# A change to a kernel

A Trainium2 kernel in raw Bass. Each change is traced through the code before it is run; then its result is given, and at the end why.

## The inputs

The reference program's inputs, by name, type and shape:

~~~text
x: float32 [3125, 128]
src: int32 [53125]
dst: int32 [53125]
edge_attr_128: float32 [53125, 128]
edge_type_3: int32 [53125]
edge_weight: float32 [53125]
L0_gnn_W1: float32 [128, 32]
L0_gnn_b1: float32 [32]
L0_gnn_W2: float32 [32, 64]
L0_gnn_b2: float32 [64]
L0_gnn_W3: float32 [64, 128]
L0_gnn_b3: float32 [128]
L1_gnn_w1: float32 [128, 128]
L1_gnn_w2: float32 [128, 128]
L1_gnn_w3: float32 [128, 128]
L1_gnn_w4: float32 [128, 128]
L1_gnn_w5: float32 [128, 128]
L1_gnn_w6: float32 [128, 128]
L1_gnn_mlp_w1: float32 [128, 256]
L1_gnn_mlp_b1: float32 [256]
L1_gnn_mlp_w2: float32 [256, 128]
L1_gnn_mlp_b2: float32 [128]
L1_gnn_gamma: float32 [128]
L1_gnn_beta: float32 [128]
L2_gnn_W: float32 [128, 128]
L2_gnn_b: float32 [128]
L2_gnn_a1: float32 [1]
L2_gnn_gamma: float32 [128]
L2_gnn_beta: float32 [128]
L2_gnn_a2: float32 [1]
L3_gnn_weight: float32 [3, 128, 128]
~~~

## The kernel

This version passes the check below. Parts that the changes do not touch are left out, as marked.

~~~python
import concourse.bass as bass
from concourse import mybir
from contextlib import ExitStack
FP32 = mybir.dt.float32
BF16 = mybir.dt.bfloat16
I32 = mybir.dt.int32
ALU = mybir.AluOpType
ACT = mybir.ActivationFunctionType
AX = mybir.AxisListType
P = 125
GRP = 5
CUT = 3
PARTS = ((0, CUT), (CUT, GRP))
# ... lines 14 to 17 left out
def build(nc, t, out, last_layer=4):
    N, D = t["x"].shape
    E = t["src"].shape[0]
    NT = N // P
    ET = E // P
    GR = ET // GRP
    GE = GRP * P
    BL = E // P
    LB = ET // GRP
# ... lines 27 to 33 left out
    with ctx:
        def sb(name, shape, dt=FP32):
            return ctx.enter_context(nc.sbuf_tensor(name, shape, dt))
        def dram(name, shape, dt=FP32):
            return nc.dram_tensor(name, shape, dt, kind="Internal").ap()
        sems = {}
        def sem(name):
            if name not in sems:
                sems[name] = ctx.enter_context(nc.semaphore(name))
            return sems[name]
        keep_d = dram("keep_d", (E,), BF16)
        reset_d = dram("reset_d", (E + 1,), BF16)
        deg_d = dram("deg_d", (E, 1))
        table = [dram("table1", (N, D1)), dram("table2", (N, D1)), dram("table3", (N, D2)), None,
# ... lines 48 to 59 stand in the diff
        last_edge = sb("last_edge", [P, NT], I32)
        block_row = sb("block_row", [P, NT], I32)
        occupied = sb("occupied", [P, NT])
# ... lines 63 to 69 left out
        w_e3 = sb("w_e3", [D, D])
        w_e5 = sb("w_e5", [D, D])
# ... lines 72 to 81 left out
        own = sb("own", [P, NT, D])
# ... lines 83 to 85 left out
        small = sb("small", [128, 8, NT])
        tmp2n = tmp2[0:P, :].rearrange("p (i d) -> p i d", d=D)
        def ends(d):
            return arena[:, 0:NT * d].rearrange("p (i d) -> p i d", d=d)
        rows = sb("rows", [P, GRP, D])
# ... lines 91 to 97 stand in the diff
        run_m = sb("run_m", [D, 1 + GE])
        logit = sb("logit", [D, GE])
        fall = sb("fall", [D, GE])
        alpha = sb("alpha", [D, GE])
        beta = sb("beta", [D, GE])
        betax = sb("betax", [D, GE])
        eT = sb("eT", [D, GE])
        uT = sb("uT", [D, GE])
        rows_out = sb("rows_out", [P, GRP * 2 * D])
        PS = ctx.enter_context(nc.psum_tensor("PS", [128, 8 * BANK], FP32))
        def bank(b, p, n, at=0):
            return PS[0:p, b * BANK + at:b * BANK + at + n]
        def tiles(dr, p=P):
            return dr.rearrange("(i p) d -> p i d", p=p)
        ctx.enter_context(nc.allow_non_contiguous_dma(reason="index lists and columns of weights, once"))
        block = ctx.enter_context(nc.Block())
        GCN = {0: (D1, table[0], srcT), 1: (D1, table[1], srcT), 2: (D2, table[2], srcT),
               4: (D, table[4], srcT), 5: (D, table[5], relT)}
        ORDER = {0: 0, 1: 1, 2: 2, 4: 3, 5: 4}
        @block.gpsimd
# ... lines 118 to 123 stand in the diff
            nc.gpsimd.iota(block_row[:, :], [[P, NT]], base=0, channel_multiplier=1).then_inc(sem("node_numbers"), 1)
            eng.wait_ge(sem("ident_cleared"), 1)
            nc.gpsimd.affine_select(out=ident[:, :], in_=ident[:, :], compare_op=ALU.not_equal, fill=1.0,
                                    base=0, pattern=[[-1, 128]], channel_multiplier=1).then_inc(sem("const_ready"), 1)
            eng.wait_ge(sem("block_row_ready"), 1)
            dst_blocks = t["dst"].rearrange("(b l) -> b l", l=BL)
            arena_i = arena[:, :].bitcast(I32)
            for i in range(NT):
                eng.indirect_dma_start(out=arena_i[:, i * BL:(i + 1) * BL], out_offset=None, in_=dst_blocks,
                                       in_offset=bass.IndirectOffsetOnAxis(ap=block_row[:, i:i + 1], axis=0)
                                       ).then_inc(sem("block_landed"), 16)
            eng.wait_ge(sem("last_edge_ready"), 1)
            eng.wait_ge(sem("deg_stored"), 16)
            for i in range(NT):
                eng.indirect_dma_start(out=small[0:P, 0, i:i + 1], out_offset=None, in_=deg_d,
                                       in_offset=bass.IndirectOffsetOnAxis(ap=last_edge[:, i:i + 1], axis=0)
                                       ).then_inc(sem("deg_landed"), 16)
            def gather(dst_ap, tab, index):
                return eng.indirect_dma_start(out=dst_ap, out_offset=None, in_=tab,
                                              in_offset=bass.IndirectOffsetOnAxis(ap=index, axis=0))
            def gather_pass(k):
                d, tab, index = GCN[k]
                base = ORDER[k] * GR
                staged = ORDER[k] * (GR + 1) * GRP
                eng.wait_ge(sem(f"table_stored{k}"), 16)
                for b in range(GRP):
                    eng.wait_ge(sem("idx_staged"), staged + b + 1)
                    if base:
                        eng.wait_ge(sem("rows_turned"), (base - 1) * GRP + (b + 1))
                    gather(rows[:, b, 0:d], tab, idx[:, b:b + 1]).then_inc(sem(f"rows_landed{b}"), 16)
                with nc.gpsimd.Fori(1, GR, 1) as g:
                    for b in range(GRP):
                        eng.wait_ge(sem("idx_staged"), g * GRP + (staged + b + 1))
                        nc.gpsimd.nop(nofuse=True)
                        eng.wait_ge(sem("rows_turned"), (g + (base - 1)) * GRP + (b + 1))
                        nc.gpsimd.nop(nofuse=True)
                        gather(rows[:, b, 0:d], tab, idx[:, b:b + 1]).then_inc(sem(f"rows_landed{b}"), 16)
            def fetch_ends(k):
                w = WIDTH[k]
                eng.wait_ge(sem(f"sums_stored{k}"), 1)
# ... lines 164 to 181 stand in the diff
                    for part in range(2):
                        part_gathers(g, part, False)
            for k in range(3):
# ... lines 185 to 193 left out
        def _(eng):
            arrive = sem("edge_lists_landed")
            for n, name in enumerate(("src", "dst", "edge_type_3", "edge_weight")):
# ... lines 197 to 199 left out
                eng.dma_start(view.rearrange("r (j p) -> r j p", j=GRP),
                              t[name].rearrange("(j r p) -> r j p", j=GRP, p=P)).then_inc(arrive, 16)
            blk = sem("blocks_landed")
            own_i = own[:, :, :].rearrange("p i d -> p (i d)").bitcast(I32)
            eng.dma_start(own_i[:, 0:BL], t["dst"].rearrange("(p l) -> p l", l=BL)).then_inc(blk, 16)
            eng.dma_start(own_i[1:P, BL:BL + 1], t["dst"].rearrange("(p l) -> p l", l=BL)[0:P - 1, BL - 1:BL]).then_inc(blk, 16)
            eng.dma_start(own_i[0:1, BL:BL + 1], t["dst"].rearrange("(a n) -> a n", a=1)[:, 0:1]).then_inc(blk, 16)
            eng.dma_start(own[:, :, :].rearrange("p i d -> p (i d)")[:, 2 * BL:3 * BL],
                          t["edge_weight"].rearrange("(p l) -> p l", l=BL)).then_inc(blk, 16)
            own_r = own_i[0:1, 3 * BL:3 * BL + 3 * P].rearrange("a (c p) -> a c p", c=3)
# ... lines 210 to 215 stand in the diff
                loads.append((att_w[:, c, :], t["L1_gnn_" + n]))
            loads += [(w_e3[:, :], t["L1_gnn_w3"]), (w_e5[:, :], t["L1_gnn_w5"]), (mlp1[:, :], t["L1_gnn_mlp_w1"]),
# ... lines 218 to 228 left out
            for dst_ap, src_ap in loads:
                eng.dma_start(dst_ap, src_ap).then_inc(wl, 16)
# ... lines 231 to 233 left out
            eng.dma_start(reset_v[:, 0:E].rearrange("a (p l) -> (a p) l", l=BL), reset_blocks(own)).then_inc(sem("keep_stored"), 16)
            eng.dma_start(reset_v[:, E:E + 1], reset_blocks(own)[0:1, 0:1]).then_inc(sem("keep_stored"), 16)
# ... lines 236 to 238 left out
            eng.wait_ge(sem("carry_row_ready"), 1)
            eng.dma_start(small[0:P, 1, 0:1], carry_row(own)).then_inc(sem("carry_landed"), 16)
# ... lines 241 to 246 stand in the diff
                    src_ap = reset_v[:, bass.ds(g * GE + (a * P + 1), (b - a) * P)]
# ... lines 248 to 283 stand in the diff
            for k, w in ((0, D1), (1, D1), (2, D2)):
# ... lines 285 to 294 stand in the diff
            if last_layer >= 4:
                tab = table[5].rearrange("(r i p) d -> p i r d", p=P, r=NREL)
# ... lines 297 to 302 left out
                eng.sem_inc(sem("table_stored5"), 16)
                stream(5)
            eng.wait_ge(sem("out_ready"), 1)
            eng.dma_start(tiles(out), x[:, :, :]).then_inc(sem("out_stored"), 16)
            eng.wait_ge(sem("out_stored"), 16)
        @block.tensor
        def _(pe):
            count = {"groups": 0, "turned": 0}
            pe.wait_ge(sem("const_ready"), 1)
            for n in range(4):
                pe.wait_ge(sem("lists_float"), n + 1)
                for j in range(GRP):
                    ins = nc.tensor.transpose(bank(n, P, LB, j * LB), list_f(tmp, tmp2, n)[0:LB, j * P:(j + 1) * P], ident[0:LB, 0:LB])
                ins.then_inc(sem("lists_turned"), 1)
            pe.wait_ge(sem("block_rows_float"), 1)
            nc.tensor.matmul(bank(4, P, P), ones[0:1, 0:P], small_row(x6), start=True, stop=True).then_inc(sem("block_first_spread"), 1)
            def to_channels(src, d, ready, value=1):
                pe.wait_ge(sem(ready), value)
                for a in range(0, NT, 4):
# ... lines 322 to 324 left out
                    for i in range(a, min(a + 4, NT)):
                        ins = nc.tensor.transpose(bank(n % 2, d, P, (i - a) * P), src[:, i, 0:d], ident[0:P, 0:P])
# ... lines 327 to 329 left out
            def node_product(w, width, k, per_bank):
                for j, a in enumerate(range(0, NT, per_bank)):
# ... lines 332 to 335 left out
                    for i in range(a, min(a + per_bank, NT)):
                        ins = nc.tensor.matmul(bank(2 + n % 6, P, width, (i - a) * width), xT[0:k, i * P:(i + 1) * P],
                                               w, start=True, stop=True)
                    ins.then_inc(sem("products_ready"), 1)
                    count["groups"] += 1
            def gcn_pass(k):
                d = WIDTH[k]
                base = ORDER[k] * GR
                def forward(g, part, first):
                    a, b = PARTS[part]
                    if not first:
                        pe.wait_ge(sem("scanned"), (g + (base - 1)) * 2 + (part + 1))
                    for i in range(a, b):
                        pe.wait_ge(sem("rows_weighted"), (g + base) * GRP + (i + 1))
                        if d < 128:
                            nc.tensor.nop(nofuse=True)
                        nc.tensor.transpose(bank(part, d, P, (i - a) * P), rows[:, i, 0:d], ident[0:P, 0:P]
                                            ).then_inc(sem("rows_turned"), 1)
                def back(g, part):
                    a, b = PARTS[part]
                    pe.wait_ge(sem("scanned"), (g + base) * 2 + (part + 1))
                    if d < 128:
                        nc.tensor.nop(nofuse=True)
                    for i in range(a, b):
                        ins = nc.tensor.transpose(bank(2 + part, P, d, (i - a) * d), run_s[0:d, i * P:(i + 1) * P], ident[0:d, 0:d])
                    ins.then_inc(sem("sums_turned"), 1)
                forward(0, 0, base == 0)
                forward(0, 1, base == 0)
                with nc.tensor.Fori(0, GR - 1, 1) as g:
                    for part in range(2):
                        pe.wait_ge(sem("rows_out_filled"), (g + base) * 2 + (part + 1))
                        back(g, part)
                        forward(g + 1, part, False)
                for part in range(2):
# ... lines 370 to 378 stand in the diff
                    for i in range(a, b):
                        ins = nc.tensor.transpose(bank(0, D, P, (i - a) * P), e_rows[:, i, :], ident[0:P, 0:P])
                    ins.then_inc(sem("e_turned"), 1)
# ... lines 382 to 401 stand in the diff
                    pe.wait_ge(sem("att_scanned"), g * 2 + (part + 1))
                    pe.wait_ge(sem("att_rows_out_filled"), g * 2 + (part + 1))
                    for i in range(a, b):
# ... lines 405 to 416 stand in the diff
            pe.wait_ge(sem("lists_copied"), 4)
            pe.wait_ge(sem("weights_landed"), 16 * WEIGHT_LOADS)
# ... lines 419 to 427 left out
            to_channels(tmp, D2, "conv3_input")
            node_product(w3[:, :], D, D2, BANK // D)
# ... lines 430 to 436 stand in the diff
                hid = 0
                for a in range(0, NT, 4):
# ... lines 439 to 441 left out
                    for h in range(HD // 128):
                        ins = nc.tensor.matmul(bank(h, 128, m), mlp1[:, h * 128:(h + 1) * 128], xT[:, a * P:a * P + m],
                                               start=True, stop=True)
                        ins.then_inc(sem("hidden_ready"), 1)
# ... lines 446 to 449 left out
                    for i in range(a, min(a + 4, NT)):
                        for h in range(HD // 128):
                            ins = nc.tensor.matmul(bank(2 + n % 6, P, D, (i - a) * D), hidden(eT, uT, h)[:, (i - a) * P:(i - a + 1) * P],
                                                   mlp2[:, h, :], start=(h == 0), stop=(h == HD // 128 - 1))
                    ins.then_inc(sem("products_ready"), 1)
                    count["groups"] += 1
            if last_layer >= 3:
# ... lines 457 to 468 left out
                for a in range(0, NT, 4):
                    n = count["groups"]
                    pe.wait_ge(sem("products_taken"), n - 5)
                    for i in range(a, min(a + 4, NT)):
                        ins = nc.tensor.transpose(bank(2 + n % 6, P, D, (i - a) * D), tmp2[:, i * P:(i + 1) * P], ident[:, :])
# ... lines 474 to 481 left out
        def _(act):
            count = {"turned": 0, "groups": 0, "steps": 0}
            def done(ins):
                count["steps"] += 1
                ins.then_inc(sem("scalar_steps"), 1)
                act.wait_ge(sem("scalar_steps"), count["steps"])
            def copy_channels(d):
                for a in range(0, NT, 4):
# ... lines 490 to 492 left out
                    nc.scalar.activation(xT[0:d, a * P:a * P + m], bank(n % 2, d, m), ACT.Copy).then_inc(sem("channels_copied"), 1)
                    count["turned"] += 1
            def gcn_pass(k):
                d = WIDTH[k]
                base = ORDER[k] * GR
                def weigh(g, part):
                    a, b = PARTS[part]
                    for i in range(a, b):
                        act.wait_ge(sem(f"rows_landed{i}"), (g + (base + 1)) * 16)
                        nc.scalar.activation(rows[:, i, 0:d], rows[:, i, 0:d], ACT.Copy,
                                             scale=weightT[:, bass.ds(g * GRP + i, 1)]).then_inc(sem("rows_weighted"), 1)
                def empty(g, part):
                    a, b = PARTS[part]
                    act.wait_ge(sem("sums_turned"), (g + base) * 2 + (part + 1))
                    nc.scalar.activation(rows_out[:, a * d:b * d], bank(2 + part, P, (b - a) * d), ACT.Copy
# ... lines 508 to 514 stand in the diff
                    act.wait_ge(sem("rows_out_free"), g + (base + 1))
                    for part in range(2):
                        empty(g, part)
                        weigh(g + 1, part)
                act.wait_ge(sem("rows_out_free"), GR + base)
                for part in range(2):
                    empty(GR - 1, part)
            def attention_pass():
                def forward(g, part):
                    a, b = PARTS[part]
                    n = (b - a) * P
                    cols = slice(a * P, b * P)
                    act.wait_ge(sem("e_turned"), g * 2 + (part + 1))
                    nc.scalar.activation(eT[:, cols], bank(0, D, n), ACT.Copy).then_inc(sem("att_e_copied"), 1)
                    act.wait_ge(sem("att_u_turned"), g * 2 + (part + 1))
                    nc.scalar.activation(uT[:, cols], bank(1, D, n), ACT.Copy).then_inc(sem("att_u_copied"), 1)
                def exps(g, part):
                    a, b = PARTS[part]
                    cols = slice(a * P, b * P)
                    c = g * 2 + part
                    act.wait_ge(sem("att_falls_made"), c + 1)
                    nc.scalar.activation(beta[:, cols], fall[:, cols], ACT.Relu)
                    nc.scalar.activation(alpha[:, cols], fall[:, cols], ACT.Relu, scale=-1.0).then_inc(sem("att_clipped"), 1)
# ... lines 538 to 569 stand in the diff
                act.wait_ge(sem("norm_variance"), n + 1)
                nc.scalar.activation(small[0:P, 3, :], small[0:P, 2, :], ACT.Sqrt).then_inc(sem("norm_roots"), 1)
            copy_channels(D)
            act.wait_ge(sem("deg_clamped"), 1)
            nc.scalar.activation(small[0:P, 3, :], small[0:P, 2, :], ACT.Sqrt).then_inc(sem("deg_roots"), 1)
            gcn_pass(0)
            act.wait_ge(sem("elu_input"), 1)
            nc.scalar.activation(tmp2n[:, :, 0:D1], tmp2n[:, :, 0:D1], ACT.Exp).then_inc(sem("elu_exp"), 1)
# ... lines 578 to 580 left out
            nc.scalar.activation(tmp2n[:, :, 0:D2], tmp2n[:, :, 0:D2], ACT.Exp).then_inc(sem("elu_exp"), 1)
# ... lines 582 to 584 left out
            if last_layer >= 2:
                copy_channels(D)
                for i in range(NT):
# ... lines 588 to 593 left out
                    nc.scalar.activation(x6[:, i, :], bank(b, P, D, 3 * D), ACT.Copy).then_inc(sem("products_taken"), 1)
# ... lines 595 to 620 left out
        def _(dve):
            V = nc.vector
            count = {"steps": 0, "groups": 0, "norms": 0}
            def done(ins):
                count["steps"] += 1
                ins.then_inc(sem("vector_steps"), 1)
                dve.wait_ge(sem("vector_steps"), count["steps"])
                return ins
# ... lines 629 to 632 left out
            for n in range(2):
                V.tensor_copy(list_f(tmp, tmp2, n)[0:LB, :], lists_i[:, n * GE:(n + 1) * GE]).then_inc(sem("lists_float"), 1)
            dve.wait_ge(sem("lists_float"), 1)
            V.scalar_tensor_tensor(list_f(tmp, tmp2, 2)[0:LB, :], lists_i[:, 2 * GE:3 * GE], float(N), list_f(tmp, tmp2, 0)[0:LB, :],
                                   ALU.mult, ALU.add).then_inc(sem("lists_float"), 1)
            V.tensor_copy(list_f(tmp, tmp2, 3)[0:LB, :], tmp2[0:LB, 3 * GE:4 * GE]).then_inc(sem("lists_float"), 1)
# ... lines 639 to 648 left out
            dve.sem_inc(sem("keep_ready"), 1)
            rr = own_i[0:1, 3 * BL:3 * BL + 3 * P].rearrange("a (c p) -> a c p", c=3)
            done(V.tensor_copy(small_row(x6), rr[:, 0, :]))
            dve.sem_inc(sem("block_rows_float"), 1)
            sumw = run_w(own)
            done(V.memset(own_f[:, 5 * BL:5 * BL + 1], 0.0))
            done(V.tensor_tensor_scan(sumw, keep_f, own_f[:, 2 * BL:3 * BL], 0.0, ALU.mult, ALU.add))
# ... lines 656 to 662 stand in the diff
            cmp = x6[:, :, 0:P]
            xfirst = small_bc(x6)
            bc_first = bank(4, P, P)
            done(V.tensor_tensor(cmp_buf(arena), bc_first[:, None, :].to_broadcast([P, NT, P]),
                                 node_id[:, :, None].to_broadcast([P, NT, P]), ALU.is_le))
            done(V.tensor_reduce(small[0:P, 4, :], cmp_buf(arena), AX.X, ALU.add))
            done(V.tensor_scalar(small[0:P, 4, :], small[0:P, 4, :], -1.0, 0.0, ALU.add, ALU.max))
            done(V.tensor_copy(block_row[:, :], small[0:P, 4, :]))
            dve.sem_inc(sem("block_row_ready"), 1)
# ... lines 672 to 682 left out
            dve.sem_inc(sem("carry_row_ready"), 1)
# ... lines 684 to 688 left out
            dve.sem_inc(sem("degree_ready"), 1)
            dve.wait_ge(sem("block_landed"), 16 * NT)
            arena_i = arena[:, :].bitcast(I32)
            junk = tmp2[0:P, 0:BL]
            for i in range(NT):
                done(V.tensor_scalar(junk, arena_i[:, i * BL:(i + 1) * BL], node_id[:, i:i + 1], 0.0, ALU.is_le, ALU.add,
                                     accum_out=small[0:P, 5, i:i + 1]))
                done(V.tensor_scalar(junk, arena_i[:, i * BL:(i + 1) * BL], node_id[:, i:i + 1], 0.0, ALU.is_equal, ALU.add,
# ... lines 697 to 702 stand in the diff
            dve.wait_ge(sem("deg_landed"), 16 * NT)
            done(V.tensor_tensor(small[0:P, 0, :], small[0:P, 0, :], occupied[:, :], ALU.mult))
            done(V.tensor_scalar(small[0:P, 0, :], small[0:P, 0, :], 1.0, None, ALU.add))
            done(V.tensor_scalar(small[0:P, 2, :], small[0:P, 0, :], 1e-30, None, ALU.max))
            dve.sem_inc(sem("deg_clamped"), 1)
# ... lines 708 to 724 left out
            def gcn_pass(k):
                d = WIDTH[k]
                base = ORDER[k] * GR
                kbase = k * GR
                def stage(g, b):
                    V.tensor_copy(idx[:, b:b + 1], GCN[k][2][:, bass.ds(g * GRP + b, 1)]).then_inc(sem("idx_staged"), 1)
                def scan(g, part):
# ... lines 732 to 738 left out
                    V.tensor_tensor_scan(run_s[0:d, a * P:b * P], keep[0:d, a * P:b * P], bank(part, d, (b - a) * P),
                                         before, ALU.mult, ALU.add).then_inc(sem("scanned"), 1)
# ... lines 741 to 743 left out
                dve.wait_ge(sem("scanned"), base * 2 + 1)
                scan(0, 1)
                with V.Fori(1, GR, 1) as g:
                    for part in range(2):
                        dve.wait_ge(sem("scanned"), (g + base) * 2 + part)
                        dve.wait_ge(sem("sums_turned"), (g + (base - 1)) * 2 + (part + 1))
# ... lines 750 to 753 left out
            def elu(dst_ap, src_ap, w, n):
                done(V.tensor_scalar(tmp2n[:, :, 0:w], src_ap, 0.0, None, ALU.min))
                dve.sem_inc(sem("elu_input"), 1)
# ... lines 757 to 759 left out
            def layer_norm(dst_ap, src_ap):
# ... lines 761 to 764 left out
                dve.sem_inc(sem("norm_centred"), 1)
                dve.wait_ge(sem("norm_squares"), n + 1)
                done(V.tensor_reduce(small[0:P, 2, :], tmp2n, AX.X, ALU.add))
                done(V.tensor_scalar(small[0:P, 2, :], small[0:P, 2, :], 1.0 / D, EPS, ALU.mult, ALU.add))
                dve.sem_inc(sem("norm_variance"), 1)
                dve.wait_ge(sem("norm_roots"), n + 1)
# ... lines 771 to 782 stand in the diff
                if k == 0:
                    done(V.tensor_tensor(tmp[:, :, 0:w], tmp[:, :, 0:w], chan(row_of["L0_gnn_b1"], NT, w), ALU.add))
                    elu(tmp[:, :, 0:w], tmp[:, :, 0:w], w, 1)
                    done(V.tensor_tensor(own[:, :, 0:w], tmp[:, :, 0:w], each(dinv, w), ALU.mult))
                    dve.sem_inc(sem("table_ready1"), 1)
                elif k == 1:
                    dve.sem_inc(sem("conv2_input"), 1)
# ... lines 790 to 794 left out
                    dve.sem_inc(sem("table_ready2"), 1)
                else:
                    dve.sem_inc(sem("conv3_input"), 1)
# ... lines 798 to 801 left out
                    dve.sem_inc(sem("x_new"), 1)
            def attention_pass():
                def first_half(g, part, first):
# ... lines 805 to 808 left out
                    dve.wait_ge(sem("att_edges_mixed"), c + 1)
                    dve.wait_ge(sem("att_u_copied"), c + 1)
                    V.tensor_tensor(logit[:, cols], bank(2 + part, D, n), uT[:, cols], ALU.mult
                                    ).then_inc(sem("att_logits_made"), 1)
                    if part == 0 and not first:
                        V.tensor_copy(run_m[:, 0:1], run_m[:, GE:GE + 1]).then_inc(sem("att_max_carried"), 1)
                        dve.wait_ge(sem("att_max_carried"), g)
                    dve.wait_ge(sem(f"keep_landed{part}"), (g + (3 * GR + 1)) * 16)
                    dve.wait_ge(sem("att_logits_made"), c + 1)
                    V.tensor_tensor_scan(run_m[:, 1 + a * P:1 + b * P], logit[:, cols], keep[:, cols],
                                         run_m[:, a * P:a * P + 1], ALU.max, ALU.add).then_inc(sem("att_max_scanned"), 1)
                    dve.wait_ge(sem("att_max_scanned"), c + 1)
# ... lines 821 to 824 left out
                def second_half(g, part, first):
# ... lines 826 to 835 left out
                    at = a * P - 1 if part else GE - 1
                    V.tensor_tensor_scan(run_s[:, cols], alpha[:, cols], beta[:, cols], run_s[:, at:at + 1],
                                         ALU.mult, ALU.add)
                    dve.wait_ge(sem("att_betax_made"), c * 2 + 1)
                    V.scalar_tensor_tensor(betax[:, cols], betax[:, cols], SLOPE, betax[:, cols], ALU.mult, ALU.max
                                           ).then_inc(sem("att_betax_made"), 1)
# ... lines 842 to 855 stand in the diff
                second_half(GR - 1, 0, False)
                second_half(GR - 1, 1, False)
            def affine(v):
                done(V.tensor_tensor(v, v, chan(row_of["L1_gnn_gamma"], NT, D), ALU.mult))
                done(V.tensor_tensor(v, v, chan(row_of["L1_gnn_beta"], NT, D), ALU.add))
            if last_layer >= 2:
                count["groups"] += NT
                dve.wait_ge(sem("products_taken"), count["groups"])
# ... lines 864 to 870 stand in the diff
                both = ends(2 * D)
                num, den = both[:, :, 0:D], both[:, :, D:2 * D]
                done(V.tensor_tensor(tmp[:, :, :], k_node, den, ALU.mult))
# ... lines 874 to 881 left out
                dve.sem_inc(sem("mlp_input"), 1)
# ... lines 883 to 888 left out
                dve.sem_inc(sem("x_new"), 1)
            if last_layer >= 3:
                dve.sem_inc(sem("table_ready4"), 1)
# ... lines 892 to 894 left out
                dve.sem_inc(sem("l2_input"), 1)
# ... lines 896 to 916 left out
                dve.sem_inc(sem("l2_variance"), 1)
# ... lines 918 to 922 left out
                dve.sem_inc(sem("l2_normed"), 1)
                products(D, 4, lambda a, m, ps: V.tensor_tensor(x[:, a:a + m, :], ps, x[:, a:a + m, :], ALU.add))
                layer_norm(x[:, :, :], x[:, :, :])
                dve.sem_inc(sem("x_new"), 1)
            if last_layer >= 4:
                for i in range(NT):
# ... lines 929 to 932 left out
                    V.tensor_copy(rel_buf(arena)[:, i % SLOTS, :], bank(2 + n % 6, P, NREL * D)).then_inc(sem("products_taken"), 1)
                    count["groups"] += 1
                    dve.wait_ge(sem("products_taken"), count["groups"])
                    dve.sem_inc(sem("rel_rows_ready"), 1)
                gcn_pass(5)
                dve.wait_ge(sem("ends_landed5"), 16 * NT)
                done(V.tensor_tensor(ends(D), ends(D), each(occupied, D), ALU.mult))
                done(V.scalar_tensor_tensor(x[:, :, :], ends(D), 0.0, x[:, :, :], ALU.max, ALU.add))
                layer_norm(x[:, :, :], x[:, :, :])
# ... lines 942 to 948 stand in the diff
    return a[:, :, :].rearrange("p i d -> p (i d)")
def keep_blocks(own):
# ... lines 951 to 993 left out
~~~

## The check

Each version is built for the chip and then run in the instruction-level simulator with its race detector on. The run must end, and the outputs must be finite and agree with the reference within bounds. A version can fail by a data race, a semaphore race, a deadlock, NaN or inf, wrong values, a read of memory that it has not written, or a refusal by the build. The simulator fills memory that was never written with NaN and refuses most reads of bytes that still belong to an earlier tile. The race detector takes semaphore waits and drains, with what follows from them, as order. Queue order serves between TensorE's matmuls and transposes, except in the row-tile case below; on another engine it does not order a compute instruction's write after an earlier compute instruction's read, whatever the distance. It also counts as data races, when nothing orders them, two engines on one PSUM bank and 32-partition quadrant, reads included; two matmuls from different row tiles of one tiling mode into one bank and quadrant; and two Pool instructions in which different Q7 cores both read or both write the same 16 partitions, the cores being counted from each operand's start partition. A wait on an engine's compute instruction covers its earlier compute instructions. Most reads of SBUF or PSUM bytes last written under another tensor's name are refused, padding included.

## Change 1, to the kernel above

~~~diff
--- before.py
+++ after.py
@@ -48,12 +48,14 @@
                  dram("table5", (N, D)), dram("table6", (NREL * N, D))]
         u_table = dram("u_table", (N, D))
         v_table = dram("v_table", (N, D))
+        spread_v = dram("spread_v", (E + N, D))
+        before_d = dram("before_d", (N + 1,))
         WIDTH = [D1, D1, D2, 2 * D, D, D]
         sums_d = [dram(f"sums{k}", (E, w)) for k, w in enumerate(WIDTH)]
         ident = sb("ident", [128, 128])
         ones = sb("ones", [1, 128])
         srcT = sb("srcT", [P, ET + GRP], I32)
-        dstT = sb("dstT", [P, ET + GRP], I32)
+        dstT = sb("dstT", [P, ET])
         relT = sb("relT", [P, ET + GRP], I32)
         weightT = sb("weightT", [P, ET])
         node_id = sb("node_id", [P, NT])
@@ -91,7 +93,12 @@
         v_rows = sb("v_rows", [P, GRP, D])
         e_rows = sb("e_rows", [P, GRP, D])
         idx = sb("idx", [P, GRP], I32)
-        v_idx = sb("v_idx", [P, GRP], I32)
+        dst_row = sb("dst_row", [P, GE], I32)
+        same = sb("same", [P, GE])
+        zeros = sb("zeros", [P, D])
+        start_dst = sb("start_dst", [LB, GRP], I32)
+        start_v = sb("start_v", [LB, GRP, D])
+        first_edge = sb("first_edge", [P, NT], I32)
         keep = sb("keep", [128, GE], BF16)
         run_s = sb("run_s", [D, GE])
         run_n = sb("run_n", [D, GE])
@@ -118,6 +125,7 @@
         def _(eng):
             nc.gpsimd.memset(ident[:, :], 0.0).then_inc(sem("ident_cleared"), 1)
             nc.gpsimd.memset(ones[:, :], 1.0)
+            nc.gpsimd.memset(zeros[:, :], 0.0)
             nc.gpsimd.memset(run_s[:, :], 0.0)
             nc.gpsimd.memset(run_n[:, :], 0.0)
             nc.gpsimd.memset(run_m[:, :], NEG)
@@ -164,18 +172,24 @@
                 for i in range(NT):
                     gather(arena[:, i * w:(i + 1) * w], sums_d[k], last_edge[:, i:i + 1]).then_inc(sem(f"ends_landed{k}"), 16)
             def attention_pass():
+                eng.wait_ge(sem("first_edge_ready"), 1)
+                eng.wait_ge(sem("uv_ready"), 1)
+                eng.wait_ge(sem("spread_zeroed"), 16 * (ET // NT))
+                for i in range(NT):
+                    eng.indirect_dma_start(out=spread_v, out_offset=bass.IndirectOffsetOnAxis(ap=first_edge[:, i:i + 1], axis=0),
+                                           in_=tmp2n[:, i, :], in_offset=None).then_inc(sem("v_spread"), 16)
                 eng.wait_ge(sem("uv_stored"), 32)
+                for j in range(GRP):
+                    gather(start_v[:, j, :], v_table, start_dst[:, j:j + 1]).then_inc(sem("start_v_landed"), 16)
                 def part_gathers(g, part, first):
                     a, b = PARTS[part]
                     if not first:
-                        eng.wait_ge(sem("att_edges_mixed"), (g - 1) * 2 + (part + 1))
-                    nc.gpsimd.tensor_copy(idx[:, a:b], srcT[:, bass.ds(g * GRP + a, b - a)])
-                    nc.gpsimd.tensor_copy(v_idx[:, a:b], dstT[:, bass.ds(g * GRP + a, b - a)]).then_inc(sem("att_idx_staged"), 1)
+                        eng.wait_ge(sem("att_u_turned"), (g - 1) * 2 + (part + 1))
+                    nc.gpsimd.tensor_copy(idx[:, a:b], srcT[:, bass.ds(g * GRP + a, b - a)]).then_inc(sem("att_idx_staged"), 1)
                     eng.wait_ge(sem("att_idx_staged"), g * 2 + (part + 1))
                     nc.gpsimd.nop(nofuse=True)
                     for i in range(a, b):
                         gather(rows[:, i, :], u_table, idx[:, i:i + 1]).then_inc(sem(f"att_rows_landed{i}"), 16)
-                        gather(v_rows[:, i, :], v_table, v_idx[:, i:i + 1]).then_inc(sem(f"att_rows_landed{i}"), 16)
                 for part in range(2):
                     part_gathers(0, part, True)
                 with nc.gpsimd.Fori(1, GR, 1) as g:
@@ -210,6 +224,7 @@
             for c, at in ((0, 0), (1, BL - 1)):
                 eng.dma_start(own_r[:, c, :], t["dst"].rearrange("(a p l) -> a p l", a=1, l=BL)[:, :, at]).then_inc(blk, 16)
             eng.dma_start(x[:, :, :], tiles(t["x"])).then_inc(sem("x_landed"), 16)
+            eng.dma_start(start_dst[:, :], t["dst"].rearrange("(j r p) -> r j p", j=GRP, p=P)[:, :, 0]).then_inc(sem("start_dst_landed"), 16)
             wl = sem("weights_landed")
             loads = [(w1[:, :], t["L0_gnn_W1"]), (w2[:, :], t["L0_gnn_W2"]), (w3[:, :], t["L0_gnn_W3"])]
             for c, n in enumerate(("w1", "w2", "w4", "w6")):
@@ -241,6 +256,15 @@
             eng.wait_ge(sem("degree_ready"), 1)
             eng.dma_start(deg_d.rearrange("(p l) a -> p (l a)", l=BL), run_w(own)).then_inc(sem("deg_stored"), 16)
             eng.wait_ge(sem("keep_stored"), 48)
+            for c in range(ET // NT):
+                eng.dma_start(tiles(spread_v[0:E, :])[:, c * NT:(c + 1) * NT, :], zeros[:, None, :].to_broadcast([P, NT, D])
+                              ).then_inc(sem("spread_zeroed"), 16)
+            before_v = before_d.rearrange("(a n) -> a n", a=1)
+            eng.wait_ge(sem("last_edge_ready"), 1)
+            eng.dma_start(before_v[:, 0:1], zeros[0:1, 0:1]).then_inc(sem("before_stored"), 16)
+            eng.dma_start(before_v[:, 1:N + 1].rearrange("a (i p) -> (a p) i", p=P), small[0:P, 7, :]).then_inc(sem("before_stored"), 16)
+            eng.wait_ge(sem("before_stored"), 32)
+            eng.dma_start(small[0:P, 6, :], before_v[:, 0:N].rearrange("a (i p) -> (a p) i", p=P)).then_inc(sem("before_landed"), 16)
             def load_keep(k, g, part):
                 a, b = PARTS[part]
                 if k == 3:
@@ -248,36 +272,61 @@
                 else:
                     src_ap = keep_d.rearrange("(a n) -> a n", a=1)[:, bass.ds(g * GE + a * P, (b - a) * P)]
                 eng.dma_start(keep[:, a * P:b * P], src_ap.to_broadcast([128, (b - a) * P])).then_inc(sem(f"keep_landed{part}"), 16)
-            def stream(k, extra=None):
+            def stream(k):
                 d = WIDTH[k]
                 out_v = sums_d[k].rearrange("(i p) d -> p i d", p=P)
-                pre = "att_" if k == 3 else ""
-                base = 0 if k == 3 else ORDER[k] * GR
+                base = ORDER[k] * GR
                 def store(g):
-                    eng.wait_ge(sem(pre + "rows_out_filled"), (g + base) * 2 + (2 + FREE[pre]))
+                    eng.wait_ge(sem("rows_out_filled"), (g + base) * 2 + (2 + FREE))
                     eng.dma_start(out_v[:, bass.ds(g * GRP, GRP), :],
-                                  rows_out[:, 0:GRP * d].rearrange("p (b d) -> p b d", d=d)).then_inc(sem(pre + "sums_written"), 16)
-                    eng.wait_ge(sem(pre + "sums_written"), (g + (base + 1)) * 16)
-                    eng.sem_inc(sem(pre + "rows_out_free"), 1)
-                def edge_rows(g, part):
-                    a, b = PARTS[part]
-                    eng.dma_start(e_rows[:, a:b, :], tiles(t["edge_attr_128"])[:, bass.ds(g * GRP + a, b - a), :]
-                                  ).then_inc(sem(f"e_rows_landed{part}"), 16)
+                                  rows_out[:, 0:GRP * d].rearrange("p (b d) -> p b d", d=d)).then_inc(sem("sums_written"), 16)
+                    eng.wait_ge(sem("sums_written"), (g + (base + 1)) * 16)
+                    eng.sem_inc(sem("rows_out_free"), 1)
                 for part in range(2):
                     load_keep(k, 0, part)
-                    if k == 3:
-                        edge_rows(0, part)
                 with nc.sync.Fori(0, GR - 1, 1) as g:
-                    if k == 3:
-                        for part in range(2):
-                            eng.wait_ge(sem("e_turned"), g * 2 + (part + 1))
-                            edge_rows(g + 1, part)
                     for part in range(2):
-                        eng.wait_ge(sem("att_max_scanned" if k == 3 else "scanned"), (g + base) * 2 + (part + 1))
+                        eng.wait_ge(sem("scanned"), (g + base) * 2 + (part + 1))
                         load_keep(k, g + 1, part)
                     store(g)
                 store(GR - 1)
                 eng.sem_inc(sem(f"sums_stored{k}"), 1)
+            def attention_loads():
+                def edge_rows(g, part):
+                    a, b = PARTS[part]
+                    eng.dma_start(e_rows[:, a:b, :], tiles(t["edge_attr_128"])[:, bass.ds(g * GRP + a, b - a), :]
+                                  ).then_inc(sem(f"e_rows_landed{part}"), 16)
+                def dst_rows(g, part):
+                    a, b = PARTS[part]
+                    src_ap = t["dst"].rearrange("(a n) -> a n", a=1)[:, bass.ds(g * GE + a * P, (b - a) * P)]
+                    eng.dma_start(dst_row[:, a * P:b * P], src_ap.to_broadcast([P, (b - a) * P])
+                                  ).then_inc(sem(f"dst_row_landed{part}"), 16)
+                def spread_rows(g, part):
+                    a, b = PARTS[part]
+                    eng.dma_start(v_rows[:, a:b, :], tiles(spread_v[0:E, :])[:, bass.ds(g * GRP + a, b - a), :]
+                                  ).then_inc(sem(f"v_rows_landed{part}"), 16)
+                for part in range(2):
+                    edge_rows(0, part)
+                    dst_rows(0, part)
+                    load_keep(3, 0, part)
+                eng.wait_ge(sem("v_spread"), 16 * NT)
+                eng.wait_ge(sem("start_v_landed"), 16 * GRP)
+                eng.dma_start(spread_v[0:E, :].rearrange("(j r p) d -> r j p d", j=GRP, p=P)[:, :, 0, :], start_v[:, :, :]
+                              ).then_inc(sem("start_v_stored"), 16)
+                eng.wait_ge(sem("start_v_stored"), 16)
+                for part in range(2):
+                    spread_rows(0, part)
+                with nc.sync.Fori(0, GR - 1, 1) as g:
+                    for part in range(2):
+                        c = g * 2 + (part + 1)
+                        eng.wait_ge(sem("e_turned"), c)
+                        edge_rows(g + 1, part)
+                        eng.wait_ge(sem("att_same_made"), c)
+                        dst_rows(g + 1, part)
+                        eng.wait_ge(sem("att_edges_mixed"), c)
+                        spread_rows(g + 1, part)
+                        eng.wait_ge(sem("att_max_scanned"), c)
+                        load_keep(3, g + 1, part)
             def store_table(k, ap_src):
                 eng.wait_ge(sem(f"table_ready{k}"), 1)
                 eng.dma_start(tiles(table[k]), ap_src).then_inc(sem(f"table_stored{k}"), 16)
@@ -285,10 +334,10 @@
                 store_table(k, own[:, :, 0:w])
                 stream(k)
             if last_layer >= 2:
-                eng.wait_ge(sem("u_ready"), 1)
+                eng.wait_ge(sem("uv_ready"), 1)
                 eng.dma_start(tiles(u_table), tmp[:, :, :]).then_inc(sem("uv_stored"), 16)
                 eng.dma_start(tiles(v_table), tmp2n).then_inc(sem("uv_stored"), 16)
-                stream(3)
+                attention_loads()
             if last_layer >= 3:
                 store_table(4, x[:, :, :])
                 stream(4)
@@ -370,9 +419,10 @@
                     pe.wait_ge(sem("rows_out_filled"), (GR - 1 + base) * 2 + (part + 1))
                     back(GR - 1, part)
             def attention_pass():
-                def forward(g, part, c, first):
+                def forward(g, part, c):
                     a, b = PARTS[part]
                     n = (b - a) * P
+                    later = c is not None and not isinstance(c, int)
                     pe.wait_ge(sem(f"e_rows_landed{part}"), (g + 1) * 16)
                     if c is not None:
                         pe.wait_ge(sem("att_e_copied"), c)
@@ -382,20 +432,22 @@
                     if c is not None:
                         pe.wait_ge(sem("att_u_copied"), c)
                     for i in range(a, b):
-                        pe.wait_ge(sem(f"att_rows_landed{i}"), (g + 1) * 32)
+                        pe.wait_ge(sem(f"att_rows_landed{i}"), (g + 1) * 16)
                         ins = nc.tensor.transpose(bank(1, D, P, (i - a) * P), rows[:, i, :], ident[0:P, 0:P])
                     ins.then_inc(sem("att_u_turned"), 1)
+                    if later:
+                        pe.wait_ge(sem("att_logits_made"), (g - 1) * 2 + (part + 1))
+                    pe.wait_ge(sem(f"v_rows_landed{part}"), (g + 1) * 16)
+                    pe.wait_ge(sem("att_same_made"), g * 2 + (part + 1))
+                    for i in range(a, b):
+                        nc.tensor.matmul(bank(2 + part, D, P, (i - a) * P), v_rows[:, i, :], same[:, i * P:(i + 1) * P],
+                                         start=(i == a), stop=False)
                     pe.wait_ge(sem("att_e_copied"), g * 2 + (part + 1))
-                    if not first:
-                        pe.wait_ge(sem("att_logits_made"), (g - 1) * 2 + (part + 1))
-                    nc.tensor.matmul(bank(2 + part, D, n), w_e3[:, :], eT[:, a * P:b * P], start=True, stop=False)
-                    for i in range(a, b):
-                        ins = nc.tensor.matmul(bank(2 + part, D, P, (i - a) * P), v_rows[:, i, :], ident[0:P, 0:P],
-                                               start=False, stop=(i == b - 1))
-                    ins.then_inc(sem("att_edges_mixed"), 1)
-                    if not first:
-                        pe.wait_ge(sem("att_scanned"), (g - 1) * 2 + (part + 1))
-                    nc.tensor.matmul(bank(4 + part, D, n), w_e5[:, :], eT[:, a * P:b * P], start=True, stop=True
+                    nc.tensor.matmul(bank(2 + part, D, n), w_e3[:, :], eT[:, a * P:b * P], start=False, stop=True
+                                     ).then_inc(sem("att_edges_mixed"), 1)
+                def branch(g, part):
+                    a, b = PARTS[part]
+                    nc.tensor.matmul(bank(4 + part, D, (b - a) * P), w_e5[:, :], eT[:, a * P:b * P], start=True, stop=True
                                      ).then_inc(sem("att_x5_ready"), 1)
                 def back(g, part):
                     a, b = PARTS[part]
@@ -405,12 +457,14 @@
                         nc.tensor.transpose(bank(6, P, D, (i - a) * 2 * D), run_n[:, i * P:(i + 1) * P], ident[:, :])
                         ins = nc.tensor.transpose(bank(6, P, D, (i - a) * 2 * D + D), run_s[:, i * P:(i + 1) * P], ident[:, :])
                     ins.then_inc(sem("att_sums_turned"), 1)
-                forward(0, 0, None, True)
-                forward(0, 1, 1, True)
+                for part in range(2):
+                    forward(0, part, 1 if part else None)
+                    branch(0, part)
                 with nc.tensor.Fori(0, GR - 1, 1) as g:
                     for part in range(2):
+                        forward(g + 1, part, g * 2 + (2 + part))
                         back(g, part)
-                        forward(g + 1, part, g * 2 + (2 + part), False)
+                        branch(g + 1, part)
                 for part in range(2):
                     back(GR - 1, part)
             pe.wait_ge(sem("x_landed"), 16)
@@ -430,7 +484,7 @@
             if last_layer >= 2:
                 to_channels(x, D, "x_new", 1)
                 node_product(att_w[:, :, :].rearrange("p c d -> p (c d)"), 4 * D, D, 1)
-                pe.wait_ge(sem("u_ready"), 1)
+                pe.wait_ge(sem("uv_ready"), 1)
                 attention_pass()
                 to_channels(tmp, D, "mlp_input")
                 pe.wait_ge(sem("channels_copied"), count["turned"])
@@ -508,7 +562,7 @@
                                          ).then_inc(sem("rows_out_filled"), 1)
                 if base == 0:
                     act.sem_inc(sem("rows_out_free"), 1)
-                    act.sem_inc(sem("rows_out_filled"), FREE[""])
+                    act.sem_inc(sem("rows_out_filled"), FREE)
                 weigh(0, 0)
                 weigh(0, 1)
                 with nc.scalar.Fori(0, GR - 1, 1) as g:
@@ -538,32 +592,42 @@
                     act.wait_ge(sem("att_clipped"), c + 1)
                     nc.scalar.activation(beta[:, cols], beta[:, cols], ACT.Exp, scale=-1.0)
                     nc.scalar.activation(alpha[:, cols], alpha[:, cols], ACT.Exp, scale=-1.0).then_inc(sem("att_exps_made"), 1)
-                def empty(g, part):
-                    a, b = PARTS[part]
+                sums_v = tiles(sums_d[3])
+                def empty(g, part, first=False):
+                    a, b = PARTS[part]
+                    if not first:
+                        act.wait_ge(sem(f"att_sums_written{part}"), g * 16)
                     act.wait_ge(sem("att_sums_turned"), g * 2 + (part + 1))
                     nc.scalar.activation(rows_out[:, a * 2 * D:b * 2 * D], bank(6, P, (b - a) * 2 * D), ACT.Copy
                                          ).then_inc(sem("att_rows_out_filled"), 1)
+                    act.wait_ge(sem("att_rows_out_filled"), g * 2 + (part + 2))
+                    act.dma_start(sums_v[:, bass.ds(g * GRP + a, b - a), :],
+                                  rows_out[:, a * 2 * D:b * 2 * D].rearrange("p (b d) -> p b d", d=2 * D)
+                                  ).then_inc(sem(f"att_sums_written{part}"), 16)
                 def forward_later(g, part):
                     act.wait_ge(sem("att_logits_made"), (g - 1) * 2 + (part + 1))
                     act.wait_ge(sem("att_x5_ready"), (g - 1) * 2 + (part + 1))
                     forward(g, part)
-                act.sem_inc(sem("att_rows_out_free"), 1)
-                act.sem_inc(sem("att_rows_out_filled"), FREE["att_"])
+                act.sem_inc(sem("att_rows_out_filled"), 1)
                 forward(0, 0)
                 forward(0, 1)
                 exps(0, 0)
-                with nc.scalar.Fori(0, GR - 1, 1) as g:
+                def step(g, first):
+                    forward_later(g + 1, 0)
                     exps(g, 1)
-                    act.wait_ge(sem("att_rows_out_free"), g + 1)
-                    empty(g, 0)
-                    forward_later(g + 1, 0)
+                    empty(g, 0, first)
+                    forward_later(g + 1, 1)
                     exps(g + 1, 0)
-                    empty(g, 1)
-                    forward_later(g + 1, 1)
+                    empty(g, 1, first)
+                step(0, True)
+                with nc.scalar.Fori(1, GR - 1, 1) as g:
+                    step(g, False)
                 exps(GR - 1, 1)
-                act.wait_ge(sem("att_rows_out_free"), GR)
                 empty(GR - 1, 0)
                 empty(GR - 1, 1)
+                for part in range(2):
+                    act.wait_ge(sem(f"att_sums_written{part}"), GR * 16)
+                act.sem_inc(sem("sums_stored3"), 1)
             def norm_help(n):
                 act.wait_ge(sem("norm_centred"), n + 1)
                 nc.scalar.activation(tmp2n, tmp[:, :, :], ACT.Square).then_inc(sem("norm_squares"), 1)
@@ -656,7 +720,7 @@
             dve.sem_inc(sem("block_sums_ready"), 1)
             for n, target in enumerate((srcT, dstT, relT, weightT)):
                 dve.wait_ge(sem("lists_turned"), n + 1)
-                if n < 3:
+                if n in (0, 2):
                     V.tensor_copy(target[:, ET:ET + GRP], bank(n, P, GRP))
                 V.tensor_copy(target[:, 0:ET], bank(n, P, ET)).then_inc(sem("lists_copied"), 1)
             dve.wait_ge(sem("block_first_spread"), 1)
@@ -697,6 +761,7 @@
                                      accum_out=small[0:P, 6, i:i + 1]))
             done(V.tensor_scalar(occupied[:, :], small[0:P, 6, :], 1.0, None, ALU.min))
             done(V.scalar_tensor_tensor(small[0:P, 5, :], small[0:P, 4, :], float(BL), small[0:P, 5, :], ALU.mult, ALU.add))
+            done(V.tensor_copy(small[0:P, 7, :], small[0:P, 5, :]))
             done(V.tensor_scalar(small[0:P, 5, :], small[0:P, 5, :], -1.0, 0.0, ALU.add, ALU.max))
             done(V.tensor_copy(last_edge[:, :], small[0:P, 5, :]))
             dve.sem_inc(sem("last_edge_ready"), 1)
@@ -771,12 +836,22 @@
                 done(V.reciprocal(small[0:P, 3, :], small[0:P, 3, :]))
                 done(V.tensor_tensor(dst_ap, tmp[:, :, :], each(small[0:P, 3, :], D), ALU.mult))
                 count["norms"] += 1
+            def find_first_edges():
+                first = small[0:P, 6, :]
+                dve.wait_ge(sem("before_landed"), 16)
+                done(V.tensor_scalar(small[0:P, 5, :], node_id[:, :], float(E), None, ALU.add))
+                done(V.tensor_tensor(first, first, small[0:P, 5, :], ALU.subtract))
+                done(V.tensor_tensor(first, first, occupied[:, :], ALU.mult))
+                done(V.tensor_tensor(first_edge[:, :], first, small[0:P, 5, :], ALU.add))
+                dve.sem_inc(sem("first_edge_ready"), 1)
             dve.wait_ge(sem("deg_stored"), 16)
             products(D1, BANK // D1, lambda a, m, ps: V.tensor_tensor(
                 own[:, a:a + m, 0:D1], ps, dinv[:, a:a + m, None].to_broadcast([P, m, D1]), ALU.mult))
             dve.sem_inc(sem("table_ready0"), 1)
             for k, w in ((0, D1), (1, D1), (2, D2)):
                 gcn_pass(k)
+                if k == 1:
+                    find_first_edges()
                 take_ends(k, w)
                 done(V.tensor_tensor(tmp[:, :, 0:w], ends(w), own[:, :, 0:w], ALU.add))
                 done(V.tensor_tensor(tmp[:, :, 0:w], tmp[:, :, 0:w], each(dinv, w), ALU.mult))
@@ -842,14 +917,27 @@
                     dve.wait_ge(sem("att_betax_made"), c * 2 + 2)
                     V.tensor_tensor_scan(run_n[:, cols], alpha[:, cols], betax[:, cols], run_n[:, at:at + 1],
                                          ALU.mult, ALU.add).then_inc(sem("att_scanned"), 1)
+                def compare(g, part):
+                    a, b = PARTS[part]
+                    dve.wait_ge(sem(f"dst_row_landed{part}"), (g + 1) * 16)
+                    for i in range(a, b):
+                        ins = V.tensor_scalar(same[:, i * P:(i + 1) * P], dst_row[:, i * P:(i + 1) * P],
+                                              dstT[:, bass.ds(g * GRP + i, 1)], None, ALU.is_equal)
+                    ins.then_inc(sem("att_same_made"), 1)
+                compare(0, 0)
+                compare(0, 1)
                 first_half(0, 0, True)
+                compare(1, 0)
                 first_half(0, 1, True)
                 second_half(0, 0, True)
+                compare(1, 1)
                 first_half(1, 0, False)
                 second_half(0, 1, True)
                 with V.Fori(1, GR - 1, 1) as g:
+                    compare(g + 1, 0)
                     first_half(g, 1, False)
                     second_half(g, 0, False)
+                    compare(g + 1, 1)
                     first_half(g + 1, 0, False)
                     second_half(g, 1, False)
                 first_half(GR - 1, 1, False)
@@ -864,7 +952,7 @@
                 for v in (tmp[:, :, :], tmp2n, k_node):
                     done(V.scalar_tensor_tensor(v, v, SLOPE, v, ALU.mult, ALU.max))
                 done(V.tensor_scalar(tmp[:, :, :], tmp[:, :, :], float(HEAD) ** -0.5, None, ALU.mult))
-                dve.sem_inc(sem("u_ready"), 1)
+                dve.sem_inc(sem("uv_ready"), 1)
                 dve.wait_ge(sem("uv_stored"), 32)
                 attention_pass()
                 dve.wait_ge(sem("ends_landed3"), 16 * NT)
@@ -942,7 +1030,7 @@
             dve.sem_inc(sem("out_ready"), 1)
 WEIGHT_LOADS = 25
 SLOTS = 6
-FREE = {"": 2, "att_": 1}
+FREE = 2
 GROUPS_BEFORE_UV = 2 + 4 + 7
 BLK = 425
 def flat(a):
~~~

### Trace

1. Hunks in order.
- DRAM `spread_v` and `before_d` are added, and `dstT` becomes FP32 `[P, ET]`.
- SBUF `dst_row`, `same`, `zeros`, `start_dst`, `start_v` and `first_edge` are added; `v_idx` goes.
- Pool clears `zeros`, scatters `tmp2n` rows (`v_spread`), gathers `start_v`, and gathers u rows only.
- Sync loads `start_dst` (`start_dst_landed`), zeroes `spread_v`, and shifts `small` row 7 through `before_d` into row 6.
- `stream(3)` becomes `attention_loads`.
- PE mixes `v_rows` with `same` in banks 2 and 3, then adds w_e3; `branch` writes banks 4 and 5; `forward` moves before `back`.
- ACT stores its own sums (`att_sums_written0/1`) with the steps reordered.
- DVE gains the row 7 copy, `find_first_edges` and `compare`; `u_ready` becomes `uv_ready`; `FREE` becomes 2.

2. Sizes. `BLK = 425` matches BL, so ET is 425 with P = 125, and LB and GR are 85. `GROUPS_BEFORE_UV = 2 + 4 + 7` fits NT = 25, which divides 425, giving 17 zeroing DMAs. Does `for c in range(ET // NT)` cover the table? 17 × 25 = 425 tiles, all E rows, and Pool waits for 16 × 17.

3. `zeros`: does Sync read it after Pool's memset? Pool's `const_ready` comes after that memset, PE waits for it before `block_first_spread`, DVE waits for that, and Sync waits for DVE's later `degree_ready`. That chain orders it.

4. First edges. Row 7 holds the count of edges with dst at most the node. Shifted by one through `before_d`, it is the first edge index. `first_edge` is (before − (E + node)) × occupied + E + node: the first edge, or a private row past E. Indices stay below E + N and are unique. Row 6 is overwritten by DMA only after `last_edge_ready`, behind the completed read that made `occupied`; DVE reads it after `before_landed`.

5. Arithmetic. `dstT` column j·85 + r is edge tile j·85 + r, and `start_dst[r, j]` is that tile's first destination. The store to `[:, :, 0, :]` under `"(j r p) d -> r j p d"` puts `start_v` at row p = 0 of the same tile. With edges sorted by destination, as the block counting assumes, each destination has one nonzero row per tile, and `same` spreads it. A node starting at p = 0 gets the same value twice by overwrite, ordered by the wait on `v_spread` 400. The values are right.

6. Index inputs of the new gathers. `gather(start_v[:, j, :], v_table, start_dst[:, j:j+1])` reads `start_dst` as its offset list. Its only writer is the Sync DMA `.then_inc(sem("start_dst_landed"), 16)`. What waits for that semaphore? The Pool lines before the gather wait on `first_edge_ready`, `uv_ready`, `spread_zeroed` and `uv_stored`. None is that DMA's semaphore, and no added line anywhere waits on the new name.

7. Could another wait carry the order? `uv_stored` and `spread_zeroed` belong to later Sync DMAs on the same queue. The Trainium skill's DMA page states that completion is not FIFO per issuing engine, and that a DMA reading what an earlier one wrote must wait on that DMA's completion semaphore. The strongly ordered increment covers only the same SDMA engine. Here the outer dims are 85, so k is 5, while `uv_stored`'s transfers on 125 partitions also give k = 5; the overlap of engines may make it land in practice. `start_dst_landed` reaches 16 with no reader, so the write and the gather's read are unordered.

8. PSUM bits in the new mix. `start=(i == a)` clears the bank's bits; the second matmul, on other columns, finds them clear and overwrites; w_e3 with `start=False` adds over all columns. The operands are SBUF FP32 with K = 125, and D fills four quadrants. Bank 2 + part is reused after `att_logits_made`. `later` is true for each loop call because `g*2 + ...` is an expression, not an int.

9. Bank 4 + part lost its explicit `att_scanned` wait, but `branch(g + 1, part)` follows `back(g, part)`, which still waits for `att_scanned` g·2 + part + 1. Bank 6 stays guarded by `att_rows_out_filled`: initial 1, so `back(0,1)` needs 2, which is `empty(0,0)`.

10. Deadlock, trip 0. PE `forward(1,0)` needs `att_same_made` 3 (DVE `compare(1,0)`, fed by `dst_rows(1,0)` after same count 1), `att_e_copied` 3 (ACT `forward_later(1,0)`, the first call of `step`) and `v_rows_landed0` 32 (after `att_edges_mixed` 1). `back(0,0)` needs `att_scanned` 1, from `second_half(0,0)` using `exps(0,0)`. `forward(1,1)` needs same 4, from `compare(1,1)` after that half. `empty(0,1)` needs `att_sums_turned` 2, hence `att_scanned` 2 from `second_half(0,1)`, after `first_half(1,0)`. Every producer is ahead. Middle trips shift by two; at the last, g = 83, Sync loads group 84 and DVE's loop ends after `compare(84, 1)`.

11. Reuse. `same` is rewritten after `first_half` has waited for `att_edges_mixed`; `dst_row` after `att_same_made`; `v_rows` after `att_edges_mixed`; `rows` and `idx` after `att_u_turned`. `alpha` and `beta` of part 0 are rewritten by `exps(g+1,0)` after `empty(g,0)`, whose `att_sums_turned` follows `att_scanned`. `rows_out` halves wait for `att_sums_written{part}` g·16, and the final wait is 85·16 = 1360 before `sums_stored3`.

12. Weighing. The loop, the counts and the values hold. The one opening is the `start_dst` load against Pool's `start_v` gather: its dedicated semaphore has no waiter. It is independent of schedule for a detector that counts waits. The values would probably be right, so a data race is the expected failure; the remaining doubt is whether a wait on a later DMA of that queue is credited to the earlier one.

Verdict before the run: it fails with a data race (chance of passing: 23 in 100).

### Result

The version failed with a semaphore race.

~~~text
SemaphoreRace: The program ends on core 0 but no engine of the core is ordered after these semaphore increments. Wait for each on core 0 before the program ends (a plain Pool drain also waits for Pool's own DMAs):
  semaphore $148 start_dst_landed: SP (I-1321) (incremented it to 16)
~~~

## Trying a fix

Steps 6 and 7 named this fault: `start_dst_landed`, which SP (I-1321) raises to 16 as semaphore $148, has no waiter. The message reports it as an unordered increment at the program's end. Pool needs that wait before its `start_v` gathers, which read `start_dst`.

~~~diff
--- before.py
+++ after.py
@@ -179,4 +179,5 @@
                     eng.indirect_dma_start(out=spread_v, out_offset=bass.IndirectOffsetOnAxis(ap=first_edge[:, i:i + 1], axis=0),
                                            in_=tmp2n[:, i, :], in_offset=None).then_inc(sem("v_spread"), 16)
+                eng.wait_ge(sem("start_dst_landed"), 16)
                 eng.wait_ge(sem("uv_stored"), 32)
                 for j in range(GRP):
~~~

The wait orders Pool after the one load that raises `start_dst_landed` by 16, so the increment has a reader and the gathers read landed indices. Sync issues that load early without waiting on the attention pass, so no cycle arises. The other new semaphores have printed waits that reach their final counts. The remaining risk is wrong values or another fault that the message at the program's end kept back. Chance of passing: 90 in 100.

The patched version passed the check.

The run confirms the forecast: with Pool ordered after the load, the program ends without a report and the values agree; it was not run on a chip. The patch cures the fault, since it waits on the load's own completion ahead of the reader, and gives up no part of the change. Whether the checker would have reported the `start_dst` access pair by itself stays open. No other printed load of the change lacks its wait.

## Why change 1 failed

The check's message carries the rule: when the program ends, some engine of the core must be ordered after each DMA's semaphore increment. The increment of `start_dst_landed` had no such engine. Before the change there was no load of `start_dst`: the `v_rows` gathers took `v_idx`, which Pool copied from `dstT` itself and covered with its wait on `att_idx_staged`.

On a chip the read lacks the wait that the rule asks for: the Trainium skill's DMA page says that a DMA reading what an earlier DMA wrote must wait for that DMA's completion semaphore, and that the same queue does not order the two. Stale offsets would fetch wrong `v_table` rows. The load is issued long before the gather, so it would likely have landed; a chip was not run.

The trace in hindsight. Steps 6 and 7 found the right line: "no added line anywhere waits on the new name". Step 12 then turned this into "a data race is the expected failure". It weighed the two accesses and did not ask what becomes of an increment that nobody waits for, although the check names a semaphore race as a class of its own beside a data race. The patched version passed with the one wait added, which bears out the line but not the predicted class.

Step 7's "so the write and the gather's read are unordered" goes further than the run shows: the message names no data race. By the step's own k = 5 for both transfers, the strongly ordered increments of `uv_stored` come after the load's writes if both use the same five engines. Step 12 named no second fault, and the run showed none.

To carry over. When a change adds a DMA with its own completion semaphore, search for a wait on that name; if there is none, and no drain or other order covers the increment, forecast the checker's report on the unwaited increment itself. Ask separately whether anything else orders the reader of the landed bytes.
